# Startup and stage-boundary overlap: split constant load, prefetch of the next input group, activation-table warm-up, and buffer zeroing spread over engines and stages

A Trainium2 kernel in raw Bass, reviewed for correctness before it was run.

## The reference

~~~python
import numpy as np
import jax
import jax.numpy as jnp
def _softmax(x, axis=-1):
    return jax.nn.softmax(x, axis=axis)
def _gelu(x):
    return jax.nn.gelu(x, approximate=True)
def _silu(x):
    return jax.nn.silu(x)
def _sigmoid(x):
    return jax.nn.sigmoid(x)
def _layernorm(x, axis=-1, eps=1e-05):
    m = jnp.mean(x, axis=axis, keepdims=True)
    v = jnp.var(x, axis=axis, keepdims=True)
    return (x - m) / jnp.sqrt(v + eps)
def _scatter_add(tgt, idx, src, axis=0):
    return tgt.at[idx].add(src)
def _segment_sum(src, seg, n):
    return jax.ops.segment_sum(src, seg, n)
kernel_name = 'mk_conv_preact_d4_conv_nhwc64_r2_331e58'
def setup_inputs(seed: int=0):
    np.random.seed(seed)
    _w = jnp.asarray
    def _rec_inputs():
        import jax
        import jax.numpy as jnp
        _gk = jax.random.key(seed)
        x = -0.000125 + 0.9999 * jax.random.normal(jax.random.fold_in(_gk, 1), (8, 128, 128, 32), jnp.float32)
        return x
    x = _rec_inputs()
    def _L0_conv_setup():
        import jax, jax.numpy as jnp
        import numpy as np
        DIM, MULTI = (32, 4)
        B, H, W = (8, 128, 128)
        def _gelu(t):
            return jax.nn.gelu(t, approximate=False)
        key = jax.random.key(seed)
        k0, k1, k2, k3 = jax.random.split(key, 4)
        x = jax.random.normal(k0, (B, H, W, DIM), dtype=jnp.float32)
        w1 = jax.random.normal(k1, (DIM, MULTI), dtype=jnp.float32)
        wg = jax.random.normal(k2, (MULTI, DIM, DIM), dtype=jnp.float32) / np.float32(np.sqrt(DIM))
        w2 = jax.random.normal(k3, (DIM, MULTI), dtype=jnp.float32) / np.float32(np.sqrt(MULTI))
        return {'x': x, 'w1': w1, 'wg': wg, 'w2': w2}
    _L0_conv_all = _L0_conv_setup()
    _L0_conv_in = {k: v for k, v in _L0_conv_all.items() if k in ('w1', 'wg', 'w2')}
    del _L0_conv_all
    def _L1_conv_setup():
        import jax, jax.numpy as jnp
        import numpy as np
        from jax import lax
        def make_fir_kernel():
            k1 = np.array([1.0, 3.0, 3.0, 1.0], np.float32)
            k2 = np.outer(k1, k1)
            k2 /= np.sum(np.abs(k2))
            return k2.astype(np.float32)
        key = jax.random.key(seed)
        x = jax.random.normal(key, (16, 128, 128, 32), dtype=jnp.float32)
        kernel = jnp.asarray(make_fir_kernel())
        return {'x': x, 'kernel': kernel}
    _L1_conv_all = _L1_conv_setup()
    _L1_conv_in = {k: v for k, v in _L1_conv_all.items() if k in ('kernel',)}
    del _L1_conv_all
    def _L2_conv_setup():
        import jax, jax.numpy as jnp
        import numpy as np
        DIM = 32
        OUT_DIM = 32
        HEADS = 4
        WS = 8
        N = WS * WS
        QK_OUT = N * HEADS + OUT_DIM
        key = jax.random.key(seed)
        k1, k2, k3 = jax.random.split(key, 3)
        x = jax.random.normal(k1, (8, 128, 128, DIM), dtype=jnp.float32)
        W_qk = jax.random.normal(k2, (QK_OUT, DIM), dtype=jnp.float32) * (1.0 / np.sqrt(DIM))
        b_qk = jax.random.normal(k3, (QK_OUT,), dtype=jnp.float32) * 0.01
        temperature = jnp.full((HEADS,), 1.0 / np.sqrt(DIM), dtype=jnp.float32)
        return {'x': x, 'W_qk': W_qk, 'b_qk': b_qk, 'temperature': temperature}
    _L2_conv_all = _L2_conv_setup()
    _L2_conv_in = {k: v for k, v in _L2_conv_all.items() if k in ('W_qk', 'b_qk', 'temperature')}
    del _L2_conv_all
    def _L3_conv_setup():
        import jax, jax.numpy as jnp
        import numpy as np
        BN_EPS = 0.001
        LEAKY_ALPHA = 0.3
        K = 3
        S = 1
        key = jax.random.key(seed)
        k1, k2 = jax.random.split(key)
        B, H, W, C = (16, 64, 64, 32)
        inputs = jax.random.normal(k1, (B, H, W, C), dtype=jnp.float32)
        W1 = jax.random.normal(k2, (C, K * K), dtype=jnp.float32) * (1.0 / np.sqrt(C))
        b1 = jnp.zeros((K * K,), dtype=jnp.float32)
        gamma = jnp.ones((C,), dtype=jnp.float32)
        beta = jnp.zeros((C,), dtype=jnp.float32)
        return {'inputs': inputs, 'W1': W1, 'b1': b1, 'gamma': gamma, 'beta': beta}
    _L3_conv_all = _L3_conv_setup()
    _L3_conv_in = {k: v for k, v in _L3_conv_all.items() if k in ('W1', 'b1', 'gamma', 'beta')}
    del _L3_conv_all
    return {'x': x, 'L0_conv_w1': _L0_conv_in['w1'], 'L0_conv_wg': _L0_conv_in['wg'], 'L0_conv_w2': _L0_conv_in['w2'], 'L1_conv_kernel': _L1_conv_in['kernel'], 'L2_conv_W_qk': _L2_conv_in['W_qk'], 'L2_conv_b_qk': _L2_conv_in['b_qk'], 'L2_conv_temperature': _L2_conv_in['temperature'], 'L3_conv_W1': _L3_conv_in['W1'], 'L3_conv_b1': _L3_conv_in['b1'], 'L3_conv_gamma': _L3_conv_in['gamma'], 'L3_conv_beta': _L3_conv_in['beta']}
def reference(x, L0_conv_w1, L0_conv_wg, L0_conv_w2, L1_conv_kernel, L2_conv_W_qk, L2_conv_b_qk, L2_conv_temperature, L3_conv_W1, L3_conv_b1, L3_conv_gamma, L3_conv_beta):
    import jax
    import jax.numpy as jnp
    def _L0_conv_ref(x, w1, wg, w2):
        import jax, jax.numpy as jnp
        import numpy as np
        DIM, MULTI = (32, 4)
        B, H, W = (8, 128, 128)
        def _gelu(t):
            return jax.nn.gelu(t, approximate=False)
        y = _gelu(x[..., :, None] * w1)
        z = _gelu(jnp.einsum('bhwim,moi->bhwmo', y, wg))
        out = jnp.einsum('bhwmc,cm->bhwc', z, w2)
        return out
    def _L1_conv_ref(x, kernel):
        import jax, jax.numpy as jnp
        import numpy as np
        from jax import lax
        def make_fir_kernel():
            k1 = np.array([1.0, 3.0, 3.0, 1.0], np.float32)
            k2 = np.outer(k1, k1)
            k2 /= np.sum(np.abs(k2))
            return k2.astype(np.float32)
        C = x.shape[-1]
        xp = jnp.pad(x, ((0, 0), (1, 2), (1, 2), (0, 0)))
        w = jnp.tile(kernel[:, :, None, None], (1, 1, 1, C))
        out = lax.conv_general_dilated(xp, w, window_strides=(1, 1), padding='VALID', dimension_numbers=('NHWC', 'HWIO', 'NHWC'), feature_group_count=C)
        return out
    def _L2_conv_ref(x, W_qk, b_qk, temperature):
        import jax, jax.numpy as jnp
        import numpy as np
        DIM = 32
        OUT_DIM = 32
        HEADS = 4
        WS = 8
        N = WS * WS
        QK_OUT = N * HEADS + OUT_DIM
        B, H, W, _ = x.shape
        qk = jnp.einsum('bhwc,oc->bhwo', x, W_qk) + b_qk
        pad_h = -H % WS
        pad_w = -W % WS
        qk = jnp.pad(qk, ((0, 0), (0, pad_h), (0, pad_w), (0, 0)))
        Hp, Wp = (H + pad_h, W + pad_w)
        H1, W1 = (Hp // WS, Wp // WS)
        ck = OUT_DIM // HEADS
        q = qk[..., :N * HEADS]
        k = qk[..., N * HEADS:]
        q = q.reshape(B, WS, H1, WS, W1, HEADS, N)
        q = q.transpose(0, 2, 4, 5, 6, 1, 3).reshape(B, H1, W1, HEADS, N, WS * WS)
        k = k.reshape(B, WS, H1, WS, W1, HEADS, ck)
        k = k.transpose(0, 2, 4, 5, 6, 1, 3).reshape(B, H1, W1, HEADS, ck, WS * WS)
        attn = jnp.einsum('bxyhcp,bxyhdp->bxyhcd', q, k)
        attn = attn * temperature[None, None, None, :, None, None]
        out = attn.reshape(B, H1, W1, HEADS, WS, WS, ck)
        out = out.transpose(0, 3, 6, 1, 4, 2, 5).reshape(B, HEADS * ck, H1 * WS, W1 * WS)
        out = out[:, :, :H, :W]
        return out.transpose(0, 2, 3, 1)
    def _L3_conv_ref(inputs, W1, b1, gamma, beta):
        import jax, jax.numpy as jnp
        import numpy as np
        BN_EPS = 0.001
        LEAKY_ALPHA = 0.3
        K = 3
        S = 1
        B, H, W, C = inputs.shape
        nH = (H - K) // S + 1
        nW = (W - K) // S + 1
        ci = jnp.arange(nH) * S + K // 2
        cj = jnp.arange(nW) * S + K // 2
        centers = inputs[:, ci][:, :, cj]
        kernel = centers @ W1 + b1
        kernel = kernel.reshape(B, nH, nW, K, K, 1)
        hi = jnp.arange(nH)[:, None] * S + jnp.arange(K)[None, :]
        wi = jnp.arange(nW)[:, None] * S + jnp.arange(K)[None, :]
        patches = inputs[:, hi]
        patches = patches[:, :, :, wi]
        patches = patches.transpose(0, 1, 3, 2, 4, 5)
        weighted = patches * kernel
        yout = jnp.zeros_like(inputs).at[:, hi[:, None, :, None], wi[None, :, None, :], :].add(weighted)
        mean = jnp.mean(yout, axis=(0, 1, 2))
        var = jnp.var(yout, axis=(0, 1, 2))
        yn = (yout - mean) * jax.lax.rsqrt(var + BN_EPS) * gamma + beta
        return jnp.where(yn >= 0, yn, LEAKY_ALPHA * yn)
    def _gn(v, G=32, eps=1e-05):
        B_, H_, W_, C_ = v.shape
        g = v.reshape(B_, H_, W_, G, C_ // G)
        m = jnp.mean(g, axis=(1, 2, 4), keepdims=True)
        s = jnp.var(g, axis=(1, 2, 4), keepdims=True)
        return ((g - m) / jnp.sqrt(s + eps)).reshape(v.shape)
    def _ln_c(v, eps=1e-06):
        m = jnp.mean(v, axis=-1, keepdims=True)
        s = jnp.var(v, axis=-1, keepdims=True)
        return (v - m) / jnp.sqrt(s + eps)
    def _ln_t(v, eps=1e-05):
        m = jnp.mean(v, axis=-1, keepdims=True)
        s = jnp.var(v, axis=-1, keepdims=True)
        return (v - m) / jnp.sqrt(s + eps)
    def _to_tokens(v):
        B_, H_, W_, C_ = v.shape
        return v.reshape(B_, H_ * W_, C_)
    def _from_tokens(t, like):
        return t.reshape(like.shape)
    x = x + _L0_conv_ref(_gn(x), L0_conv_w1, L0_conv_wg, L0_conv_w2)
    x = x + _L1_conv_ref(_gn(x), L1_conv_kernel)
    x = x + _L2_conv_ref(_gn(x), L2_conv_W_qk, L2_conv_b_qk, L2_conv_temperature)
    x = x + _L3_conv_ref(_gn(x), L3_conv_W1, L3_conv_b1, L3_conv_gamma, L3_conv_beta)
    return x
_drawn_inputs = setup_inputs
def setup_inputs(seed=0):
    import zlib
    import numpy as np
    out = dict(_drawn_inputs(seed))
    spreads = {'L2_conv_temperature': (0.1767766922712326, 0.2),
     'L3_conv_b1': (0.0, 0.8),
     'L3_conv_gamma': (1.0, 0.2),
     'L3_conv_beta': (0.0, 0.1)}
    factors = {'L2_conv_b_qk': 7.649}
    for name, (base, spread) in spreads.items():
        noise = np.random.default_rng([zlib.crc32(name.encode()), seed]).standard_normal(out[name].shape)
        drawn = base * np.exp(spread * noise) if base else spread * noise
        out[name] = jnp.asarray(drawn.astype(out[name].dtype))
    for name, factor in factors.items():
        out[name] = (out[name] * factor).astype(out[name].dtype)
    return out
~~~

## The kernel before

This version passed the check below.

Parts that the change does not touch are left out, as marked.

~~~python
import numpy as np
import concourse.bass as bass
from concourse import mybir
from contextlib import ExitStack
P = 128
B, H, W, C = 8, 128, 128, 32
G = P // C
NS = B // G
PIX = W * H
MULTI = 4
HEADS, WS = 4, 8
CK = C // HEADS
NWIN = W // WS
N = WS * WS
TAPS = 4
OW, OH = 5, 13
PW, PH = OW + TAPS - 1, OH + TAPS - 1
STRIPS = -(-W // OW)
PATCHES = -(-H // OH)
HPAD = OH * PATCHES + TAPS - 1
LAST_W = W - OW * (STRIPS - 1)
COLS = 96
K9 = 9
BANK = 512
CHUNK = 4 * BANK
RING = 2
DEEP = 4
ROWS = 8
GN_EPS, BN_EPS, LEAKY = 1e-5, 1e-3, 0.3
FIELDS = [
    ("ident", P), ("wg", MULTI * G * C), ("w2", MULTI), ("fir", COLS), ("wk", P), ("temp", P), ("bk", P),
    ("wq", HEADS * N), ("bq", N), ("bkc", 1), ("tempc", 1), ("w9", COLS), ("b9", G * K9),
    ("shift", 3 * P), ("mean8", P), ("w1", MULTI), ("gamma", 1), ("beta", 1), ("gn_eps", 1), ("bn_eps", 1),
    ("root", 1), ("minus", 1),
# ... lines 35 to 39 left out
NCONST = _n
def build(nc, x, consts, choose, out):
    fp32 = mybir.dt.float32
    ALU = mybir.AluOpType
    ACT = mybir.ActivationFunctionType
    ds = bass.ds
    ctx = ExitStack()
    with ctx:
        def sb(name, cols):
            return ctx.enter_context(nc.sbuf_tensor(name, [P, cols], fp32))
        def sem(name):
            return ctx.enter_context(nc.semaphore(name))
        X = sb("X", NS * PIX)
        cst = sb("cst", NCONST)
        ST = sb("ST", NS * 4 * H)
        MW = NWIN * NWIN * (C + 1)
        work = sb("work", MW + 7168)
        stats = sb("stats", 64 * 6)
        mv = sb("mv", 2)
        co = sb("co", 16)
        l0s = sb("l0s", 2 * MULTI)
        ksum = sb("ksum", NWIN * NWIN)
        vall = sb("vall", 4 * NS)
        bns = sb("bns", 16)
        ps = ctx.enter_context(nc.psum_tensor("ps", [P, 8, BANK], fp32))
        X3 = X[:, :].rearrange("p (w h) -> p w h", h=H)
        X5 = X[:, :].rearrange("p (b w h) -> p b w h", w=W // 4, h=H)
        X4 = X[:, :].rearrange("p (j w h) -> p j w h", w=NWIN, h=H)
        def c(name, rows=slice(0, P)):
            a, n = AT[name]
            return cst[rows, a:a + n]
        ident = c("ident")
        wg = c("wg").rearrange("p (m n) -> p m n", m=MULTI)
        wq = c("wq").rearrange("p (h n) -> p h n", h=HEADS)
# ... lines 74 to 76 left out
        def columns(s, w):
            return X5[:, ds(s * 4, 4), ds(w, 1), :].rearrange("p b o h -> p (b o) h")
        def rows4(v):
            return v.rearrange("p (b h) -> p b h", b=4)
# ... lines 81 to 86 left out
        LOADS, LW = 4, 8
        stage, _e = part(0, [LOADS, G, LW * C])
        lined, _ = part(_e, [RING, LW, G, C])
        yb, _e = part(0, [DEEP, CHUNK])
        zb, _e = part(_e, [RING, CHUNK])
        acc, _ = part(_e, [CHUNK])
        strip, _e = part(0, [DEEP, HPAD, PW])
        patch, _ = part(_e, [RING, PATCHES, P])
        mall, _e0 = part(0, [NWIN, NWIN, C + 1])
        xn, _e = part(_e0, [RING, NWIN, WS, WS])
        xw, _e = part(_e, [RING, 4, P])
        kh, _e = part(_e, [RING, 4, G, P])
        mh, _e = part(_e0, [RING, NWIN, G, C])
        rs, _e = part(_e, [RING, 4, P])
        qb, _ = part(_e, [RING, NWIN // 2, WS, WS])
        T, _e = part(0, [W + 2, G * K9])
        xc, _e = part(_e, [DEEP, BANK])
        s_rows, _e = part(_e, [W * G])
        sel, _e = part(_e, [W // 4, P])
        vb, _ = part(_e, [DEEP, BANK])
        row, _o = part(0, [ROWS, BANK])
        assert _o <= (W + 2) * G * K9
        ob, _ = part(_e, [RING, G, 4, 4, C])
        ring_sems = {}
        def rsem(name, owner, ring=RING):
            s = sem(name)
            ring_sems.setdefault(owner, []).append((s, ring))
            return s
        def after(n, ring=RING):
            return n + 1 + ring
        def slot(n):
            return n + 1
        s_const = sem("consts_loaded")
        s_wk = sem("wk_scaled")
        s_stage = sem("stage_ended")
        s_passed = sem("wait_passed")
        s_load = [sem(f"chunk_loaded{u}") for u in range(LOADS)]
        s_lined = sem("chunk_lined_up")
        s_in = sem("bank_transposed")
        s_inst = sem("bank_measured")
        s_bank = sem("bank_copied")
        s_aggr = sem("moments_ready")
        s_pool = sem("pool_step")
        s_y = sem("y_ready")
        s_zp = sem("z_projected")
        s_zs = rsem("z_ready", "act")
        s_x1 = rsem("z_added", "dve")
        s_strip = sem("strip_ready")
        s_zero = sem("buffers_zeroed")
        s_pt = sem("patches_transposed")
        s_pc = rsem("patches_copied", "act")
        s_cv = sem("half_filtered")
        s_x2 = rsem("x2_written", "dve")
        s_xn = sem("windows_normalised")
        s_wt = sem("windows_projected")
        s_xw = rsem("xw_ready", "act")
        s_kh = rsem("kh_ready", "dve")
        s_m = rsem("m_summed", "pe")
        s_mc = rsem("m_copied", "act")
        s_sp = sem("sums_projected")
        s_qb = sem("query_bias_ready")
        s_xb = rsem("query_bias_added", "dve")
# ... lines 149 to 170 left out
        STAGES = 9
        UNITS = PIX // CHUNK * MULTI
        ENG = 5
        def alone(eng):
            eng.sem_inc(s_passed, 1)
        def stage_end(eng, s, k):
            eng.drain().then_inc(s_stage, 1)
            eng.wait_ge(s_stage, s * (STAGES * ENG) + (k + 1) * ENG)
            alone(eng)
        def start_rings(eng, owner):
            for s, ring in ring_sems.get(owner, []):
                eng.sem_inc(s, ring)
        def spread_s(s, n, bank):
            return nc.tensor.matmul(ps[:, bank, :], sel[:, n, :], ST[:, ds(s * (4 * H), 4 * H)], start=True, stop=True)
        block = ctx.enter_context(nc.Block())
        @block.sync
        def _(sp):
            sp.dma_start(cst[:, :], consts[:, :]).then_inc(s_const, 16)
            with sp.Fori(0, NS) as s:
                def load(n, u):
                    sp.dma_start(stage[:, u, :, :],
                                 x[ds(s * G, G), :, ds(n * LW, LW), :].rearrange("g h w c -> h g (w c)")
                                 ).then_inc(s_load[u], 16)
                for u in range(LOADS):
                    load(u, u)
                with sp.Fori(1, W // LW // LOADS) as i:
                    for u in range(LOADS):
                        sp.wait_ge(s_lined, s * 16 + i * 4 + (u - 3))
                        alone(sp)
                        load(i * LOADS + u, u)
                for k in range(STAGES):
                    if k == 5:
                        sp.dma_start(sel[:, :, :], choose[:, :, :]).then_inc(s_sel, 16)
                    stage_end(sp, s, k)
            with sp.Fori(0, NS) as s:
                with sp.Fori(0, 4) as i:
                    for u in range(RING):
                        sp.wait_ge(s_fe, after(s * 32 + i * 8 + (4 * u + 3), DEEP))
                        for g in range(G):
                            o = out.rearrange("i h (b w) c -> h i b (w c)", b=4)
                            o = o[:, ds(s * G + g, 1), :, ds(i * (8 * C) + 4 * C * u, 4 * C)].rearrange("h a b w -> h (a b) w")
                            sp.dma_start(o, ob[:, u, g, :, :, :].rearrange("p b w c -> p b (w c)")).then_inc(s_out[u], 16)
            for u in range(RING):
                sp.wait_ge(s_out[u], NS * 4 * 64 + 64)
        @block.tensor
        def _(pe):
            start_rings(pe, "pe")
            pe.sem_inc(s_in, 2 * RING)
            pe.sem_inc(s_cv, 2 * RING)
            pe.sem_inc(s_r, 2 * RING)
            pe.wait_ge(s_const, 16)
            with pe.Fori(0, NS) as s:
                with pe.Fori(0, W // LW // LOADS) as i:
                    for u in range(LOADS):
                        pe.wait_ge(s_lined, s * 16 + i * 4 + (u + 1))
                        for b in range(2):
                            pe.wait_ge(s_bank, s * 32 + i * 8 + (2 * u + b + 1))
                            for w in range(4):
                                last = pe.transpose(ps[:, 2 * u + b, w * H:(w + 1) * H],
                                                    lined[:, u % 2, 4 * b + w, :, :].rearrange("p g c -> p (g c)"), ident)
                            last.then_inc(s_in, 1)
                stage_end(pe, s, 0)
                with pe.Fori(0, PIX // CHUNK) as i:
                    for m in range(MULTI):
# ... lines 235 to 237 left out
                        for b in range(4):
                            last = pe.matmul(ps[:, 4 * (m % 2) + b, :], wg[:, m, :], yb[:, m, b * BANK:(b + 1) * BANK],
                                             start=True, stop=True)
                        last.then_inc(s_zp, 1)
                stage_end(pe, s, 1)
                def to_patches(t, u):
                    pe.wait_ge(s_strip, s * STRIPS + t + 1)
                    pe.wait_ge(s_pc, slot(s * STRIPS + t))
                    for k in range(PATCHES):
                        at = 3 * BANK * (u % 2) + k * P
                        last = pe.transpose(ps[:, at // BANK, at % BANK:at % BANK + P],
                                            strip[:, u, OH * k:OH * k + PH, :].rearrange("p h w -> p (h w)"), ident)
                    last.then_inc(s_pt, 1)
                def filtered(t, u):
# ... lines 252 to 268 left out
                def project(w1, n, xu, hf):
# ... lines 270 to 273 left out
                    pe.wait_ge(s_kh, slot(nn))
                    for what, bank in ((ident, 0), (c("wk"), 2)):
                        for pp in range(4):
                            h1 = 2 * (4 * hf + pp)
# ... lines 278 to 358 left out
                stage_end(pe, s, 5)
                for k in range(K9):
                    ki, kj = divmod(k, 3)
                    mvg = T[:, 2 - kj:2 - kj + W, :].rearrange("p w (g k) -> p w g k", k=K9)[:, :, :, k]
                    last = pe.matmul(ps[:, 7, :], shift[:, ki, :], mvg, start=(k == 0), stop=(k == K9 - 1))
                last.then_inc(s_sm, 1)
                pe.wait_ge(s_ss, s + 1)
                for b in range(4):
                    last = pe.transpose(ps[:, 6, b * H:b * H + H], s_rows[:, b * P:b * P + P], ident)
                last.then_inc(s_sm, 1)
                stage_end(pe, s, 6)
# ... lines 370 to 375 left out
            pe.wait_ge(s_g, 2)
            pe.matmul(ps[:, DEEP, 0:NS], c("mean8"), bns[:, 0:2], start=True, stop=True).then_inc(s_g, 1)
            pe.wait_ge(s_g, 7)
            pe.matmul(ps[:, DEEP + 1, 0:NS], c("mean8"), bns[:, 4:6], start=True, stop=True).then_inc(s_g, 1)
            with pe.Fori(0, NS) as s:
                def out_s(n):
                    pe.wait_ge(s_fv, slot(s * 32 + n))
                    spread_s(s, n, n % DEEP).then_inc(s_fc, 1)
                def out_t(n):
# ... lines 385 to 387 left out
                    for w in range(4):
                        last = pe.transpose(ps[:, DEEP + n % DEEP, w * P:w * P + P], row[:, n % ROWS, w * H:w * H + H],
                                            ident)
                    last.then_inc(s_ft, 1)
                for n in range(DEEP + 1):
                    out_s(n)
                for n in range(32):
                    if n + DEEP + 1 < 32:
                        out_s(n + DEEP + 1)
                    out_t(n)
        @block.scalar
        def _(act):
            start_rings(act, "act")
            act.sem_inc(s_bank, 8)
            act.sem_inc(s_out[0], 64)
            act.sem_inc(s_out[1], 64)
            with act.Fori(0, NS) as s:
                with act.Fori(0, 4) as i:
                    for b in range(8):
                        act.wait_ge(s_inst, s * 32 + i * 8 + b + 1)
                        act.activation(X[:, ds(s * PIX + i * 8 * BANK + b * BANK, BANK)], ps[:, b, :], ACT.Copy
                                       ).then_inc(s_bank, 1)
                stage_end(act, s, 0)
                def gelu_y(i, m):
                    act.activation(yb[:, m, :], X[:, ds(s * PIX + i * CHUNK, CHUNK)], ACT.Gelu,
                                   scale=l0s[:, m:m + 1], bias=l0s[:, MULTI + m:MULTI + m + 1]).then_inc(s_y, 1)
                def gelu_z(i, m):
                    k = s * UNITS + i * MULTI + m
                    act.wait_ge(s_zp, k + 1)
                    act.wait_ge(s_x1, slot(k))
                    act.activation(zb[:, m % 2, :], ps[:, 4 * (m % 2):4 * (m % 2) + 4, :].rearrange("p a b -> p (a b)"),
                                   ACT.Gelu).then_inc(s_zs, 1)
                gelu_y(0, 0)
                gelu_y(0, 1)
                with act.Fori(0, PIX // CHUNK - 1) as i:
# ... lines 423 to 445 left out
                def copy_m(n, u):
                    nn = s * 32 + n
                    act.wait_ge(s_m, after(nn))
                    src = ps[:, 4 + u, :].rearrange("p (a b) -> p a b", b=N)[:, :, 0:C + 1]
                    dst = work[:, ds(n * (8 * (C + 1)), 8 * (C + 1))].rearrange("p (a b) -> p a b", b=C + 1)
                    act.activation(dst, src, ACT.Copy).then_inc(s_mc, 1)
                copy_xw(0, 0)
# ... lines 453 to 459 left out
                stage_end(act, s, 3)
                def spread_m(w1, u):
                    act.wait_ge(s_r, s * 32 + w1 * 2 + 2)
                    for g in range(G):
                        src = work[C * g:C * g + C, ds(w1 * (NWIN * (C + 1)), NWIN * (C + 1))
                                   ].rearrange("p (a b) -> p a b", b=C + 1)[:, :, 0:C]
                        last = act.activation(mh[C * g:C * g + C, u, :, g, :], src, ACT.Copy)
                    last.then_inc(s_mh, 1)
                def copy_r(n, u):
                    nn = s * 32 + n
                    act.wait_ge(s_r, after(nn) + RING)
                    act.wait_ge(s_xt, slot(nn))
                    act.activation(rs[:, u, :, :].rearrange("p a b -> p (a b)"), ps[:, u, :], ACT.Copy
                                   ).then_inc(s_rc, 1)
                act.wait_ge(s_zero, s * 3 + 3)
                spread_m(0, 0)
                with act.Fori(0, 7) as i:
                    for u in range(2):
                        w1 = i * 2 + u
                        spread_m(w1 + 1, 1 - u)
                        copy_r(w1 * 2, 0)
                        copy_r(w1 * 2 + 1, 1)
                spread_m(15, 1)
                for n in range(28, 32):
                    copy_r(n, n % 2)
                stage_end(act, s, 4)
                with act.Fori(0, 8) as i:
                    for u in range(DEEP):
                        nn = s * 32 + i * DEEP + u
                        act.wait_ge(s_tp, slot(nn))
                        act.activation(xc[:, u, :], X[:, ds(s * PIX + i * (DEEP * BANK) + u * BANK, BANK)], ACT.Identity,
                                       scale=rstd, bias=nmr).then_inc(s_xc, 1)
                for k in range(5, STAGES):
                    stage_end(act, s, k)
            for s in range(NS):
# ... lines 495 to 505 left out
                LEAD = 4
                for n in range(LEAD):
                    norm(n, n)
                with act.Fori(0, 3) as i:
                    for j in range(8):
                        norm(i * 8 + (j + LEAD), (j + LEAD) % ROWS)
                        lay(i * 8 + j, j % 4, j // 4, i)
                for j in range(8):
                    if j + LEAD < 8:
                        norm(24 + j + LEAD, j + LEAD)
                    lay(24 + j, j % 4, j // 4, 3)
        @block.vector
        def _(dve):
            start_rings(dve, "dve")
            dve.wait_ge(s_const, 16)
            dve.tensor_tensor(c("wk"), c("wk"), c("temp"), ALU.mult)
            dve.scalar_tensor_tensor(c("bkc"), c("bkc"), float(N), c("tempc"), ALU.mult, ALU.mult)
            dve.tensor_tensor(c("bk"), c("bk"), c("temp"), ALU.mult).then_inc(s_wk, 1)
            dve.wait_ge(s_wk, 1)
            with dve.Fori(0, NS) as s:
                def measure(i, u):
                    for b in range(2 * u, 2 * u + 2):
                        dve.wait_ge(s_in, after(s * 32 + i * 8 + b) + RING)
                        dve.bn_stats(stats[:, ds(i * 48 + 6 * b, 6)], ps[:, b, :]).then_inc(s_inst, 1)
                def moments(n):
                    dve.drain()
                    dve.bn_aggr(mv[:, :], stats[:, 0:6 * n]).then_inc(s_aggr, 1)
                with dve.Fori(0, 4) as i:
                    for u in range(LOADS):
                        dve.wait_ge(s_load[u], s * 64 + i * 16 + 16)
                        dve.wait_ge(s_in, s * 32 + i * 8 + (2 * u + 2))
                        dve.tensor_copy(lined[:, u % 2, :, :, :],
                                        stage[:, u, :, :].rearrange("p g (w c) -> p w g c", c=C)).then_inc(s_lined, 1)
                        if u:
                            measure(i, u - 1)
                    measure(i, LOADS - 1)
                moments(32)
                stage_end(dve, s, 0)
                with dve.Fori(0, PIX // CHUNK) as i:
                    x_in = X[:, ds(s * PIX + i * CHUNK, CHUNK)]
                    for m in range(MULTI):
                        k = s * UNITS + i * MULTI + m
                        dve.wait_ge(s_zs, after(k))
                        dve.wait_ge(s_x1, slot(k) + 1)
                        dve.scalar_tensor_tensor(acc if m < MULTI - 1 else x_in, zb[:, m % 2, :],
                                                 c("w2")[:, m:m + 1], acc if m else x_in, ALU.mult, ALU.add
                                                 ).then_inc(s_x1, 1)
                    dve.wait_ge(s_x1, after(k))
                    alone(dve)
                    for b in range(4):
                        dve.bn_stats(stats[:, ds(i * 24 + 6 * b, 6)], X[:, ds(s * PIX + i * CHUNK + b * BANK, BANK)])
                moments(32)
                stage_end(dve, s, 1)
                def norm_strip(t, u, lo, hi):
                    o = strip[:, u, 1:1 + H, lo:hi].rearrange("p h w -> p w h")
                    dve.tensor_scalar(o, X3[:, ds(s * W + t * OW + (lo - 1), hi - lo), :], rstd, nmr,
                                      ALU.mult, ALU.add).then_inc(s_strip, 1)
                half = OH * PATCHES // 2
                def add_filtered(t, u, ow):
                    nn = s * (2 * STRIPS) + t * 2
                    w0 = s * W + t * OW
                    for hf in range(2):
                        dve.wait_ge(s_cv, after(nn + hf) + RING)
                        rows = ((0, 5),) if hf == 0 else ((0, 4), (4, 5))
                        for k0, k1 in rows:
# ... lines 571 to 573 left out
                            src = src.rearrange("p k (w h) -> p w k h", h=OH)[:, :, :, 0:nh]
                            v = X3[:, ds(w0, ow), h0:h0 + nk * nh].rearrange("p w (k h) -> p w k h", h=nh)
                            last = dve.tensor_tensor(v, v, src, ALU.add)
                        last.then_inc(s_x2, 1)
                def measure_x2(t, ow):
# ... lines 579 to 581 left out
                    for hf, (a, b) in enumerate(((0, half), (half, H))):
                        dve.bn_stats(stats[:, ds(t * 12 + 6 * hf, 6)], X3[:, ds(w0, ow), a:b])
                dve.wait_ge(s_zero, s * 3 + 1)
                norm_strip(0, 0, 1, PW)
                for t in range(1, DEEP - 1):
# ... lines 587 to 593 left out
                for t in range(peeled, STRIPS):
# ... lines 595 to 599 left out
                    if nxt == STRIPS - 1:
                        dve.memset(strip[:, nxt % DEEP, 1:1 + H, LAST_W + 1:PW], 0.0)
                        norm_strip(nxt, nxt % DEEP, 0, LAST_W + 1)
                    measure_x2(t, ow)
                moments(2 * STRIPS)
                stage_end(dve, s, 2)
                def norm_windows(w1, u):
                    dve.tensor_scalar(xn[:, u, :, :, :].rearrange("p h j i -> p j i h"),
                                      X4[:, ds(s * 8, 8), ds(w1, 1), :].rearrange("p j a (i h) -> p (j a) i h", i=WS),
                                      rstd, nmr, ALU.mult, ALU.add).then_inc(s_xn, 1)
                def keys(n, u):
                    nn = s * 32 + n
                    dve.wait_ge(s_wt, nn + 1)
                    dve.wait_ge(s_m, slot(nn))
                    for hp in range(2):
                        rows = slice(N * hp, N * hp + N)
                        k_in = ps[rows, 2 + u, :].rearrange("p (a g d) -> p a g d", a=4, g=G)
                        bias = c("bk", rows).rearrange("p (o g d) -> p o g d", o=1, g=G).broadcast_to([N, 4, G, C])
                        o = kh[rows, u, :, :, N * hp:N * hp + C]
                        last = dve.tensor_tensor(o, k_in, bias, ALU.add)
                    last.then_inc(s_kh, 1)
                dve.wait_ge(s_zero, s * 3 + 2)
                norm_windows(0, 0)
                norm_windows(1, 1)
                with dve.Fori(0, 7) as i:
                    for u in range(2):
                        w1 = i * 2 + u
                        keys(w1 * 2, 0)
                        keys(w1 * 2 + 1, 1)
                        norm_windows(w1 + 2, u)
                for n in range(28, 32):
                    keys(n, n % 2)
                dve.wait_ge(s_sp, s + 1)
                dve.tensor_scalar(ksum[:, :], ps[:, 6, 0:NWIN * NWIN], c("bkc"), None, ALU.add)
                stage_end(dve, s, 3)
                with dve.Fori(0, 16) as i:
                    def half_windows(hf):
                        return X3[:, ds(s * W + i * WS, WS), 64 * hf:64 * hf + 64]
                    def measure_x3(hf):
                        dve.wait_ge(s_x3, after(s * 32 + i * 2 + hf))
                        alone(dve)
                        dve.bn_stats(stats[:, ds(i * 12 + 6 * hf, 6)], half_windows(hf))
                    def windows(hf):
                        return half_windows(hf).rearrange("p j (q i) -> p j q i", i=WS)
                    for hf in range(2):
                        dve.wait_ge(s_qb, s * 32 + i * 2 + (hf + 1))
                        dve.tensor_tensor(windows(hf), windows(hf), qb[:, hf, :, :, :].rearrange("p q j i -> p j q i"),
                                          ALU.add).then_inc(s_xb, 1)
                    for hf in range(2):
                        nn = s * 32 + i * 2 + hf
                        dve.wait_ge(s_xt, after(nn))
                        dve.wait_ge(s_xb, after(nn))
                        src = ps[:, 2 + hf, :].rearrange("p (q j i) -> p j q i", j=WS, i=WS)
                        dve.tensor_tensor(windows(hf), windows(hf), src, ALU.add).then_inc(s_x3, 1)
                    measure_x3(0)
                    measure_x3(1)
                moments(32)
                stage_end(dve, s, 4)
                with dve.Fori(0, 8) as i:
                    for u in range(DEEP):
                        nn = s * 32 + i * DEEP + u
                        dve.wait_ge(s_tp, after(nn, DEEP))
                        o = T[:, ds(i * (4 * DEEP) + 4 * u + 1, 4), :]
                        bias = c("b9").rearrange("p (o n) -> p o n", o=1).broadcast_to([P, 4, G * K9])
                        src = ps[:, u, 0:4 * COLS].rearrange("p (w n) -> p w n", n=COLS)[:, :, 0:G * K9]
                        dve.tensor_tensor(o, src, bias, ALU.add).then_inc(s_td, 1)
                dve.drain()
                dve.memset(T[:, 0:2, :], 0.0)
                dve.memset(T[:, W:W + 2, :], 0.0)
# ... lines 669 to 671 left out
                dve.wait_ge(s_sm, s * 2 + 2)
                dve.tensor_copy(ST[:, ds(s * (4 * H), 4 * H)], ps[:, 6, :])
                stage_end(dve, s, 6)
                with dve.Fori(0, 8) as i:
                    def measure_v(u):
                        dve.wait_ge(s_v, after(s * 32 + i * DEEP + u, DEEP))
                        alone(dve)
                        dve.bn_stats(stats[:, ds(i * (6 * DEEP) + 6 * u, 6)], vb[:, u, :])
                    for u in range(DEEP):
                        dve.wait_ge(s_sc, s * 32 + i * DEEP + (u + 1))
                        dve.scalar_tensor_tensor(rows4(vb[:, u, :]), columns(s, i * DEEP + u), minus_mean,
                                                 rows4(ps[:, u, :]), ALU.add, ALU.mult).then_inc(s_v, 1)
                        if u:
                            measure_v(u - 1)
                    measure_v(DEEP - 1)
                moments(32)
                stage_end(dve, s, 7)
                dve.tensor_copy(vall[:, ds(s * 4, 2)], mv[:, :])
                dve.tensor_copy(vall[:, ds(s * 4 + 2, 1)], rstd)
                dve.tensor_copy(vall[:, ds(s * 4 + 3, 1)], minus_mean)
                stage_end(dve, s, 8)
            dve.wait_ge(s_g, 3)
            va = vall[:, :].rearrange("p (s k) -> p k s", k=4)
            steps = [3]
            def step(ins):
                ins.then_inc(s_g, 1)
                steps[0] += 1
                dve.wait_ge(s_g, steps[0])
            step(dve.tensor_reduce(bns[:, 8:9], ps[:, DEEP, 0:NS], mybir.AxisListType.X, ALU.add))
            step(dve.tensor_scalar(bns[:, 4:6], bns[:, 0:2], bns[:, 8:9], None, ALU.subtract))
            step(dve.tensor_tensor(bns[:, 4:6], bns[:, 4:6], bns[:, 4:6], ALU.mult))
            dve.tensor_tensor(bns[:, 4:6], bns[:, 4:6], bns[:, 2:4], ALU.add).then_inc(s_g, 1)
            dve.wait_ge(s_g, 8)
            steps[0] = 8
            step(dve.tensor_reduce(bns[:, 9:10], ps[:, DEEP + 1, 0:NS], mybir.AxisListType.X, ALU.add))
            dve.wait_ge(s_g, 11)
            steps[0] = 11
            step(dve.tensor_tensor(bns[:, 11:12], bns[:, 10:11], c("gamma"), ALU.mult))
            step(dve.tensor_tensor(bns[:, 12:14], va[:, 2, :], bns[:, 11:12].broadcast_to([P, 2]), ALU.mult))
            step(dve.tensor_tensor(bns[:, 14:15], bns[:, 8:9], bns[:, 11:12], ALU.mult))
            step(dve.tensor_tensor(bns[:, 15:16], c("beta"), bns[:, 14:15], ALU.subtract))
            for s in range(NS):
                def scaled(n, u):
                    dve.wait_ge(s_fc, n + (s * 32 + 1))
                    dve.wait_ge(s_ft, slot(n + s * 32))
                    dve.scalar_tensor_tensor(rows4(row[:, u, :]), columns(s, n), vall[:, 4 * s + 3:4 * s + 4],
                                             rows4(ps[:, u % DEEP, :]), ALU.add, ALU.mult).then_inc(s_fv, 1)
                def leaky(n, u):
                    dve.wait_ge(s_fy, n + (s * 32 + 1))
                    dve.scalar_tensor_tensor(row[:, u, :], row[:, u, :], LEAKY, row[:, u, :], ALU.mult, ALU.max
                                             ).then_inc(s_fl, 1)
                scaled(0, 0)
                scaled(1, 1)
                with dve.Fori(0, 32 // ROWS - 1) as i:
                    for u in range(ROWS):
                        scaled(i * ROWS + (u + 2), (u + 2) % ROWS)
                        leaky(i * ROWS + u, u)
                for n in range(32 - ROWS, 32):
                    if n + 2 < 32:
                        scaled(n + 2, (n + 2) % ROWS)
                    leaky(n, n % ROWS)
        @block.gpsimd
        def _(pool):
            start_rings(pool, "pool")
            pool.wait_ge(s_const, 16)
            PS = 18
            with pool.Fori(0, NS) as s:
                cnt = [0]
                def step(ins):
                    cnt[0] += 1
                    ins.then_inc(s_pool, 1)
                    pool.wait_ge(s_pool, s * PS + cnt[0])
                    alone(pool)
                def coefficients(k):
                    pool.wait_ge(s_aggr, s * 5 + k + 1)
                    step(pool.tensor_tensor(ve, mv[:, 1:2], c("gn_eps"), ALU.add))
                    step(pool.tensor_tensor(rstd, ve, c("root"), ALU.pow))
                    step(pool.tensor_tensor(minus_mean, mv[:, 0:1], c("minus"), ALU.mult))
                    step(pool.tensor_tensor(nmr, minus_mean, rstd, ALU.mult))
                coefficients(0)
                step(pool.tensor_tensor(l0s[:, 0:MULTI], c("w1"), rstd.broadcast_to([P, MULTI]), ALU.mult))
                step(pool.tensor_tensor(l0s[:, MULTI:2 * MULTI], c("w1"), nmr.broadcast_to([P, MULTI]), ALU.mult))
                stage_end(pool, s, 0)
                coefficients(1)
                stage_end(pool, s, 1)
                pool.memset(strip[:, :, :, :], 0.0).then_inc(s_zero, 1)
                coefficients(2)
                stage_end(pool, s, 2)
                pool.memset(kh[:, :, :, :, :], 0.0)
                pool.drain()
                for hp in range(2):
                    last = pool.memset(kh[N * hp:N * hp + N, :, :, :, N * hp + C:N * hp + C + 1], 1.0)
                last.then_inc(s_zero, 1)
                stage_end(pool, s, 3)
                pool.memset(mh[:, :, :, :, :], 0.0).then_inc(s_zero, 1)
                with pool.Fori(0, NWIN) as w1:
                    for hf in range(2):
                        half = NWIN // 2
                        pool.wait_ge(s_xb, slot(s * 32 + w1 * 2 + hf))
                        pool.tensor_tensor(
                            qb[:, hf, :, :, :].rearrange("p q j i -> p q (j i)"),
                            c("bq").rearrange("p (o n) -> p o n", o=1).broadcast_to([P, half, N]),
                            ksum[:, ds(w1 * NWIN + hf * half, half)].rearrange("p (q o) -> p q o", o=1
                                                                               ).broadcast_to([P, half, N]),
                            ALU.mult).then_inc(s_qb, 1)
                coefficients(3)
                assert cnt[0] == PS
                stage_end(pool, s, 4)
                stage_end(pool, s, 5)
# ... lines 781 to 783 left out
            va = vall[:, :].rearrange("p (s k) -> p k s", k=4)
            pool.tensor_tensor(bns[:, 0:2], va[:, 0, :], va[:, 2, :], ALU.mult).then_inc(s_g, 1)
            pool.tensor_tensor(bns[:, 2:4], va[:, 1, :], va[:, 2, :], ALU.mult)
            pool.drain()
            pool.tensor_tensor(bns[:, 2:4], bns[:, 2:4], va[:, 2, :], ALU.mult).then_inc(s_g, 1)
            pool.wait_ge(s_g, 9)
            pool.tensor_tensor(bns[:, 10:11], bns[:, 9:10], c("bn_eps"), ALU.add).then_inc(s_g, 1)
            pool.wait_ge(s_g, 10)
            pool.tensor_tensor(bns[:, 10:11], bns[:, 10:11], c("root"), ALU.pow).then_inc(s_g, 1)
            with pool.Fori(0, NS) as s:
                with pool.Fori(0, 32 // ROWS) as i:
                    for u in range(ROWS):
                        n = i * ROWS + u
                        pool.wait_ge(s_fl, s * 32 + i * ROWS + (u + 1))
                        pool.tensor_tensor(rows4(row[:, u, :]), columns(s, n), rows4(row[:, u, :]), ALU.add
                                           ).then_inc(s_fo, 1)
def constants(w1, wg, w2, fir, W_qk, b_qk, temperature, W9, b9, gamma, beta):
    t = np.zeros((P, NCONST), np.float32)
    def put(name, a):
        at, n = AT[name]
        t[:, at:at + n] = np.asarray(a, np.float32).reshape(P, n)
    put("ident", np.eye(P))
    a = np.zeros((G, C, MULTI, G, C), np.float32)
    for j in range(G):
        a[j, :, :, j] = wg.transpose(2, 0, 1)
    put("wg", a)
    put("w2", np.tile(w2, (G, 1)))
# ... lines 811 to 816 left out
    for g in range(G):
        a[g, :, g] = W_qk[N * HEADS:].T
    put("wk", a)
    heads = np.repeat(temperature, CK)
    put("temp", np.broadcast_to(np.tile(heads, G), (P, P)))
    put("bk", np.broadcast_to(np.tile(b_qk[N * HEADS:], G), (P, P)))
    put("bkc", np.tile(b_qk[N * HEADS:], G))
    put("tempc", np.tile(heads, G))
# ... lines 825 to 827 left out
    put("bq", np.tile(np.repeat(bq, CK, axis=0), (G, 1)))
# ... lines 829 to 832 left out
    put("b9", np.broadcast_to(np.tile(b9, G), (P, G * K9)))
# ... lines 834 to 838 left out
    put("mean8", np.tile(np.eye(C), (G, G)) / B)
    put("w1", np.tile(w1, (G, 1)))
    put("gamma", np.tile(gamma, G))
    put("beta", np.tile(beta, G))
# ... lines 843 to 845 left out
def kernel(x, L0_conv_w1, L0_conv_wg, L0_conv_w2, L1_conv_kernel, L2_conv_W_qk, L2_conv_b_qk, L2_conv_temperature,
# ... lines 847 to 858 left out
    ins = [nc.dram_tensor(k, a.shape, mybir.dt.float32, kind="ExternalInput").ap() for k, a in arrays.items()]
    out = nc.dram_tensor("out", (B, H, W, C), mybir.dt.float32, kind="ExternalOutput").ap()
# ... lines 861 to 863 left out
~~~

## The change

The change shortens idle time at the start and between stages. The identity matrix is loaded on its own semaphore, so transposes can begin before the remaining constants arrive, and the next group's first input chunks are fetched during stage 7. A dummy Gelu pulls the activation table in before stage 1. Constant scaling moves to the Pool engine, only the padding of `strip` is zeroed, `kh` is zeroed one stage earlier, and the zeroing of `mh` is divided so that the first `spread_m` can start on a half cleared by the Vector engine.

~~~diff
--- before.py
+++ after.py
@@ -57,8 +57,9 @@
         stats = sb("stats", 64 * 6)
         mv = sb("mv", 2)
         co = sb("co", 16)
         l0s = sb("l0s", 2 * MULTI)
+        warm = sb("warm", 2)
         ksum = sb("ksum", NWIN * NWIN)
         vall = sb("vall", 4 * NS)
         bns = sb("bns", 16)
         ps = ctx.enter_context(nc.psum_tensor("ps", [P, 8, BANK], fp32))
@@ -104,9 +105,9 @@
         s_rows, _e = part(_e, [W * G])
         sel, _e = part(_e, [W // 4, P])
         vb, _ = part(_e, [DEEP, BANK])
         row, _o = part(0, [ROWS, BANK])
-        assert _o <= (W + 2) * G * K9
+        assert _o <= (W + 2) * G * K9 and LOADS * G * LW * C <= (W + 2) * G * K9 + DEEP * BANK
         ob, _ = part(_e, [RING, G, 4, 4, C])
         ring_sems = {}
         def rsem(name, owner, ring=RING):
             s = sem(name)
@@ -116,9 +117,10 @@
             return n + 1 + ring
         def slot(n):
             return n + 1
         s_const = sem("consts_loaded")
-        s_wk = sem("wk_scaled")
+        s_ident = sem("ident_loaded")
+        s_warm = sem("warm_set")
         s_stage = sem("stage_ended")
         s_passed = sem("wait_passed")
         s_load = [sem(f"chunk_loaded{u}") for u in range(LOADS)]
         s_lined = sem("chunk_lined_up")
@@ -132,8 +134,9 @@
         s_zs = rsem("z_ready", "act")
         s_x1 = rsem("z_added", "dve")
         s_strip = sem("strip_ready")
         s_zero = sem("buffers_zeroed")
+        s_zero0 = sem("first_buffer_zeroed")
         s_pt = sem("patches_transposed")
         s_pc = rsem("patches_copied", "act")
         s_cv = sem("half_filtered")
         s_x2 = rsem("x2_written", "dve")
@@ -184,25 +187,30 @@
             return nc.tensor.matmul(ps[:, bank, :], sel[:, n, :], ST[:, ds(s * (4 * H), 4 * H)], start=True, stop=True)
         block = ctx.enter_context(nc.Block())
         @block.sync
         def _(sp):
-            sp.dma_start(cst[:, :], consts[:, :]).then_inc(s_const, 16)
-            with sp.Fori(0, NS) as s:
-                def load(n, u):
-                    sp.dma_start(stage[:, u, :, :],
-                                 x[ds(s * G, G), :, ds(n * LW, LW), :].rearrange("g h w c -> h g (w c)")
-                                 ).then_inc(s_load[u], 16)
-                for u in range(LOADS):
-                    load(u, u)
+            def load(s, n, u):
+                sp.dma_start(stage[:, u, :, :],
+                             x[s * G:s * G + G, :, ds(n * LW, LW), :].rearrange("g h w c -> h g (w c)")
+                             ).then_inc(s_load[u], 16)
+            sp.dma_start(ident, consts[:, 0:P]).then_inc(s_ident, 16)
+            for u in range(LOADS):
+                load(0, u, u)
+            sp.dma_start(cst[:, P:NCONST], consts[:, P:NCONST]).then_inc(s_const, 16)
+            for s in range(NS):
                 with sp.Fori(1, W // LW // LOADS) as i:
                     for u in range(LOADS):
-                        sp.wait_ge(s_lined, s * 16 + i * 4 + (u - 3))
+                        sp.wait_ge(s_lined, i * 4 + (s * 16 + u - 3))
                         alone(sp)
-                        load(i * LOADS + u, u)
+                        load(s, i * LOADS + u, u)
                 for k in range(STAGES):
                     if k == 5:
                         sp.dma_start(sel[:, :, :], choose[:, :, :]).then_inc(s_sel, 16)
-                    stage_end(sp, s, k)
+                    if k == 7 and s + 1 < NS:
+                        for u in range(LOADS):
+                            load(s + 1, u, u)
+                    sp.drain().then_inc(s_stage, 1)
+                    sp.wait_ge(s_stage, s * (STAGES * ENG) + (k + 1) * ENG)
             with sp.Fori(0, NS) as s:
                 with sp.Fori(0, 4) as i:
                     for u in range(RING):
                         sp.wait_ge(s_fe, after(s * 32 + i * 8 + (4 * u + 3), DEEP))
@@ -217,9 +225,9 @@
             start_rings(pe, "pe")
             pe.sem_inc(s_in, 2 * RING)
             pe.sem_inc(s_cv, 2 * RING)
             pe.sem_inc(s_r, 2 * RING)
-            pe.wait_ge(s_const, 16)
+            pe.wait_ge(s_ident, 16)
             with pe.Fori(0, NS) as s:
                 with pe.Fori(0, W // LW // LOADS) as i:
                     for u in range(LOADS):
                         pe.wait_ge(s_lined, s * 16 + i * 4 + (u + 1))
@@ -398,16 +406,18 @@
         @block.scalar
         def _(act):
             start_rings(act, "act")
             act.sem_inc(s_bank, 8)
+            act.wait_ge(s_warm, 1)
             act.sem_inc(s_out[0], 64)
             act.sem_inc(s_out[1], 64)
             with act.Fori(0, NS) as s:
                 with act.Fori(0, 4) as i:
                     for b in range(8):
                         act.wait_ge(s_inst, s * 32 + i * 8 + b + 1)
                         act.activation(X[:, ds(s * PIX + i * 8 * BANK + b * BANK, BANK)], ps[:, b, :], ACT.Copy
                                        ).then_inc(s_bank, 1)
+                act.activation(warm[:, 1:2], warm[:, 0:1], ACT.Gelu)
                 stage_end(act, s, 0)
                 def gelu_y(i, m):
                     act.activation(yb[:, m, :], X[:, ds(s * PIX + i * CHUNK, CHUNK)], ACT.Gelu,
                                    scale=l0s[:, m:m + 1], bias=l0s[:, MULTI + m:MULTI + m + 1]).then_inc(s_y, 1)
@@ -470,10 +480,11 @@
                     act.wait_ge(s_r, after(nn) + RING)
                     act.wait_ge(s_xt, slot(nn))
                     act.activation(rs[:, u, :, :].rearrange("p a b -> p (a b)"), ps[:, u, :], ACT.Copy
                                    ).then_inc(s_rc, 1)
+                act.wait_ge(s_zero0, s + 1)
+                spread_m(0, 0)
                 act.wait_ge(s_zero, s * 3 + 3)
-                spread_m(0, 0)
                 with act.Fori(0, 7) as i:
                     for u in range(2):
                         w1 = i * 2 + u
                         spread_m(w1 + 1, 1 - u)
@@ -516,13 +527,8 @@
                     lay(24 + j, j % 4, j // 4, 3)
         @block.vector
         def _(dve):
             start_rings(dve, "dve")
-            dve.wait_ge(s_const, 16)
-            dve.tensor_tensor(c("wk"), c("wk"), c("temp"), ALU.mult)
-            dve.scalar_tensor_tensor(c("bkc"), c("bkc"), float(N), c("tempc"), ALU.mult, ALU.mult)
-            dve.tensor_tensor(c("bk"), c("bk"), c("temp"), ALU.mult).then_inc(s_wk, 1)
-            dve.wait_ge(s_wk, 1)
             with dve.Fori(0, NS) as s:
                 def measure(i, u):
                     for b in range(2 * u, 2 * u + 2):
                         dve.wait_ge(s_in, after(s * 32 + i * 8 + b) + RING)
@@ -629,10 +635,12 @@
                         norm_windows(w1 + 2, u)
                 for n in range(28, 32):
                     keys(n, n % 2)
                 dve.wait_ge(s_sp, s + 1)
-                dve.tensor_scalar(ksum[:, :], ps[:, 6, 0:NWIN * NWIN], c("bkc"), None, ALU.add)
+                dve.scalar_tensor_tensor(ksum[:, :], c("bkc").broadcast_to([P, NWIN * NWIN]), float(N),
+                                         ps[:, 6, 0:NWIN * NWIN], ALU.mult, ALU.add)
                 stage_end(dve, s, 3)
+                dve.memset(mh[:, 0, :, :, :], 0.0).then_inc(s_zero0, 1)
                 with dve.Fori(0, 16) as i:
                     def half_windows(hf):
                         return X3[:, ds(s * W + i * WS, WS), 64 * hf:64 * hf + 64]
                     def measure_x3(hf):
@@ -731,10 +739,13 @@
                         scaled(n + 2, (n + 2) % ROWS)
                     leaky(n, n % ROWS)
         @block.gpsimd
         def _(pool):
-            start_rings(pool, "pool")
+            pool.memset(warm[:, :], 0.0).then_inc(s_warm, 1)
             pool.wait_ge(s_const, 16)
+            pool.tensor_tensor(c("wk"), c("wk"), c("temp"), ALU.mult)
+            pool.tensor_tensor(c("bk"), c("bk"), c("temp"), ALU.mult)
+            pool.tensor_tensor(c("bkc"), c("bkc"), c("tempc"), ALU.mult)
             PS = 18
             with pool.Fori(0, NS) as s:
                 cnt = [0]
                 def step(ins):
@@ -753,17 +764,20 @@
                 step(pool.tensor_tensor(l0s[:, MULTI:2 * MULTI], c("w1"), nmr.broadcast_to([P, MULTI]), ALU.mult))
                 stage_end(pool, s, 0)
                 coefficients(1)
                 stage_end(pool, s, 1)
-                pool.memset(strip[:, :, :, :], 0.0).then_inc(s_zero, 1)
-                coefficients(2)
-                stage_end(pool, s, 2)
+                pool.memset(strip[:, :, 0:1, :], 0.0)
+                pool.memset(strip[:, :, 1 + H:HPAD, :], 0.0)
+                pool.memset(strip[:, 0, :, 0:1], 0.0).then_inc(s_zero, 1)
                 pool.memset(kh[:, :, :, :, :], 0.0)
                 pool.drain()
                 for hp in range(2):
                     last = pool.memset(kh[N * hp:N * hp + N, :, :, :, N * hp + C:N * hp + C + 1], 1.0)
                 last.then_inc(s_zero, 1)
+                coefficients(2)
+                stage_end(pool, s, 2)
                 stage_end(pool, s, 3)
+                pool.memset(mh[:, 1, :, :, :], 0.0).then_inc(s_zero, 1)
                 pool.memset(mh[:, :, :, :, :], 0.0).then_inc(s_zero, 1)
                 with pool.Fori(0, NWIN) as w1:
                     for hf in range(2):
                         half = NWIN // 2
~~~

## The check

The check is the build for the chip, then a run in the instruction-level simulator with its race detector on. The run must end, and the outputs must be finite and agree with the reference within bounds. The ways it can end:

A. it passes
B. a data race: two accesses to the same memory (SBUF, PSUM or DRAM) that nothing orders, a PSUM bank conflict among them
C. a semaphore race: a wait that different increments can meet, or an increment or clear that is not ordered with a wait and can change what the wait sees
D. deadlock or hang: instructions wait on each other for ever, whether the build finds the cycle, the simulator stops, or the run times out
E. NaN or inf turns up in an output or on the way
F. wrong values: finite, but they differ from the reference by more than the check allows
G. a read of memory that was never written or still holds another tile's data, or an access out of bounds
H. the build refuses the kernel: no space, an operand or instruction that the hardware rules do not allow, or a check of the builder such as low-precision accumulation
I. the chip stops the program with an error

## The review, before the run

**Zeroing of `mh` (least trusted).** In stage 4 three engines write this buffer.
- The Vector engine runs `dve.memset(mh[:, 0, :, :, :], 0.0).then_inc(s_zero0, 1)`.
- ScalarE waits `s_zero0 >= s + 1` and runs `spread_m(0, 0)`, which writes the diagonal blocks of `mh[:, 0]`.
- Pool runs the new `pool.memset(mh[:, 1, :, :, :], 0.0).then_inc(s_zero, 1)`. The old `pool.memset(mh[:, :, :, :, :], 0.0).then_inc(s_zero, 1)` is still there directly after it.

The full memset covers half 0 again. The last common point of the three engines is `stage_end(…, 3)`, so nothing orders Pool's full memset against the Vector memset of half 0. Nothing orders it against ScalarE's writes in `spread_m(0, 0)` either, because the only zeroing that call waits for is the one behind `s_zero0`. Half 0 is 16·4·32 = 2048 columns. Pool clears 2048 columns of half 1 first and then 4096 more, so the second memset is likely to run while ScalarE fills half 0. If it lands late it erases values that PE is about to read.

**`s_zero` counts.** Pool now increments four times per `s`: strip, `kh`, `mh[:, 1]`, full `mh`. The waits still assume three: `s * 3 + 1`, `+ 2`, `+ 3`.
- At s = 0, ScalarE's wait for 3 is met by the `mh[:, 1]` memset. `spread_m(1, 1)` is then also unordered with the full memset.
- At s = 1, the wait for 4 is already met by the fourth increment of s = 0. The strip padding is no longer protected before PE transposes it.
- At s = 1, the wait for 6 is met by the `kh` increment.
- All increments come from Pool in program order and every wait is `>=`. Nothing hangs, and this is not competing increments.

**Strip padding.** Row 0, rows 129..132 and column 0 of buffer 0 are what `norm_strip(0, 0, 1, PW)` leaves unwritten, so the values are covered. The first and third memsets overlap at one element of buffer 0 with no drain between them. The `kh` pair does have a drain, so this is a smaller doubt of the same kind.

**`kh` zeroed in stage 2.** `kh` lies at columns 11520..15616, while `strip` and `patch` end at 6816. There is no overlap.

**Prefetch.** `load(s + 1, u, u)` is issued after `stage_end` 6 and writes columns 0..4096. `T` (0..4680) was last read in stage 6. Stage 7 uses `sel` from 7240 and `vb` after it. `s_load[u]` reaches 64 in s = 0 and 80 after the prefetch, matching `s * 64 + i * 16 + 16`. The `s_lined` wait is the old formula with `s` as a Python number.

**Sync engine's stage end.** It still drains, increments once and waits for the same count; only the extra `s_passed` increment is gone.

**Constants.** In stage 0 PE needs only `ident`, covered by `s_ident`. Outside Pool, every other constant is used after `stage_end` 0, which Pool reaches only after `s_const`, its three multiplies and a drain.

**Rings.** The Pool ring start is dropped. No visible Pool-incremented semaphore (`s_qb`, `s_fo`, `s_pool`, `s_zero`, `s_g` among them) is waited on with a ring offset.

**Warm-up.** `warm` is written by Pool, ordered by `s_warm`, and holds zeros. Gelu of zero is finite and nobody reads the result.

**`ksum`.** `(bkc·tempc)·64 + ps` equals the old expression, since 64 is a power of two. It has one SBUF and one PSUM tensor input, which is allowed.

The earliest certain fault is in stage 4 of the first group, on `mh[:, 0]`. The race detector should report unordered writes before any output comparison.

Chances: A 2%, B 91%, C 2%, D 1%, E 0.5%, F 2%, G 0.5%, H 0.5%, I 0.5%.

Forecast: B

## The result

The version failed with a data race.

~~~text
RaceCondition: Single-core race (core 0)
WRITE(work) without proper synchronization with prior op WRITE(work) which is Pool instruction #20, but this WRITE is only synchronized with Pool instructions through #19.
Prior Instruction I-4286 :  PL Memset out=[dt.float32@work_set:[[15616, 128], [1064, 4], [1, 8]]] mode=Const constant=0 
Current Instruction I-4288 :  PL Memset out=[dt.float32@work_set:[[15616, 128], [8, 133]]] mode=Const constant=0  update:S[buffers_zeroed]++1
~~~

## The repair

A later version passed the same check. Against the failing version:

~~~diff
--- before.py
+++ after.py
@@ -761,29 +761,29 @@
                     step(pool.tensor_tensor(nmr, minus_mean, rstd, ALU.mult))
                 coefficients(0)
                 step(pool.tensor_tensor(l0s[:, 0:MULTI], c("w1"), rstd.broadcast_to([P, MULTI]), ALU.mult))
                 step(pool.tensor_tensor(l0s[:, MULTI:2 * MULTI], c("w1"), nmr.broadcast_to([P, MULTI]), ALU.mult))
                 stage_end(pool, s, 0)
                 coefficients(1)
                 stage_end(pool, s, 1)
                 pool.memset(strip[:, :, 0:1, :], 0.0)
                 pool.memset(strip[:, :, 1 + H:HPAD, :], 0.0)
-                pool.memset(strip[:, 0, :, 0:1], 0.0).then_inc(s_zero, 1)
+                pool.memset(strip[:, 0, 1:1 + H, 0:1], 0.0).then_inc(s_zero, 1)
                 pool.memset(kh[:, :, :, :, :], 0.0)
                 pool.drain()
                 for hp in range(2):
                     last = pool.memset(kh[N * hp:N * hp + N, :, :, :, N * hp + C:N * hp + C + 1], 1.0)
                 last.then_inc(s_zero, 1)
+                pool.drain()
                 coefficients(2)
                 stage_end(pool, s, 2)
                 stage_end(pool, s, 3)
                 pool.memset(mh[:, 1, :, :, :], 0.0).then_inc(s_zero, 1)
-                pool.memset(mh[:, :, :, :, :], 0.0).then_inc(s_zero, 1)
                 with pool.Fori(0, NWIN) as w1:
                     for hf in range(2):
                         half = NWIN // 2
                         pool.wait_ge(s_xb, slot(s * 32 + w1 * 2 + hf))
                         pool.tensor_tensor(
                             qb[:, hf, :, :, :].rearrange("p q j i -> p q (j i)"),
                             c("bq").rearrange("p (o n) -> p o n", o=1).broadcast_to([P, half, N]),
                             ksum[:, ds(w1 * NWIN + hf * half, half)].rearrange("p (q o) -> p q o", o=1
                                                                                ).broadcast_to([P, half, N]),
~~~

## Which parts matter

Each of these was run through the same check:

- only the part of the repair at lines 770 to 770 (from `pool.memset(strip[:, 0, :, 0:1], 0.0).then_inc(s_zero, 1)`) of the failing version: failed with a data race ("RaceCondition: Serialization hazard (Pool instruction with Q7 core 0 writing SBUF partitions 64-79 then Pool instruction with Q7 core 4 writing SBUF partitions 64-79): the earlier instruction is Pool instruction #25 and engine Pool is only synchronized with Pool instructions through #23 when the current instruction issues; two Q7 cores both reading, or both writing, the same 16 SBUF partitions at the same time can corrupt data and hang the Pool engine (seen on trn2 hardware). Make the Pool engine wait for the earlier instruction's completion before it is")
- only the part of the repair at lines 776 to 776 (from `coefficients(2)`) of the failing version: failed with a data race, as before
- only the part of the repair at lines 780 to 780 (from `pool.memset(mh[:, :, :, :, :], 0.0).then_inc(s_zero, 1)`) of the failing version: failed with a data race, as before
- the repair without its part at lines 770 to 770 (from `pool.memset(strip[:, 0, :, 0:1], 0.0).then_inc(s_zero, 1)`) of the failing version: failed with a data race, as before
- the repair without its part at lines 776 to 776 (from `coefficients(2)`) of the failing version: failed with a data race ("RaceCondition: Serialization hazard (Pool instruction with Q7 core 0 writing SBUF partitions 64-79 then Pool instruction with Q7 core 4 writing SBUF partitions 64-79): the earlier instruction is Pool instruction #25 and engine Pool is only synchronized with Pool instructions through #23 when the current instruction issues; two Q7 cores both reading, or both writing, the same 16 SBUF partitions at the same time can corrupt data and hang the Pool engine (seen on trn2 hardware). Make the Pool engine wait for the earlier instruction's completion before it is")
- the repair without its part at lines 780 to 780 (from `pool.memset(mh[:, :, :, :, :], 0.0).then_inc(s_zero, 1)`) of the failing version: failed with a data race, as before

## Why

The tool stopped in Pool's zeroing of the `strip` padding. The failing version replaced one whole-buffer memset with three:

- `pool.memset(strip[:, :, 0:1, :], 0.0)` clears row 0 of all four buffers. With HPAD = 133 and PW = 8, one buffer is 1064 columns. This is the message's prior write `[[15616, 128], [1064, 4], [1, 8]]`.
- `pool.memset(strip[:, :, 1 + H:HPAD, :], 0.0)` clears rows 129 to 132.
- `pool.memset(strip[:, 0, :, 0:1], 0.0).then_inc(s_zero, 1)` clears column 0 of buffer 0 over all 133 rows. This is the current write `[8, 133]`.

The third overlaps the first at row 0, column 0 of buffer 0. It also overlaps the second at four elements, rows 129 to 132. No drain or wait stands between them. The current write is therefore ordered only behind Pool #19, while the prior write is #20. That is the printed race.

The repair writes `strip[:, 0, 1:1 + H, 0:1]`. The three regions are then disjoint and cover the same padding. With this part alone the strip race is gone and a second fault appears, so the part removes the first report. It cures the overlap itself, although every write there stores 0.0.

The second fault is a Pool serialization hazard. The failing version moved `coefficients(2)` to directly after the two memsets that set 1.0 in `kh`. With N = 64, the `hp = 1` memset starts at partition 64, which matches "Q7 core 0 writing SBUF partitions 64-79". Counting from the first strip memset as #20 gives #21 and #22 for the other strip memsets, #23 for the `kh` zeroing, and #24 and #25 for the two memsets of ones, if drains carry no number. The existing `pool.drain()` then explains "through #23". The message is cut before it names the later instruction. The next Pool work in the code is `coefficients(2)`, whose operations span all 128 partitions. Its `pool.wait_ge(s_aggr, ...)` waits for the Vector engine, not for Pool. In the kernel before the change the memsets of ones were followed by `stage_end(pool, s, 3)`, which drains. The added `pool.drain()` restores that order. The repair without it fails with exactly this hazard.

The third fault is the leftover `pool.memset(mh[:, :, :, :, :], 0.0).then_inc(s_zero, 1)`. It rewrites half 1 with no drain after the memset directly before it, and it clears half 0 again with no order against the Vector engine's `dve.memset(mh[:, 0, :, :, :], 0.0)` or ScalarE's `spread_m(0, 0)`. It also makes four `s_zero` increments per group, while the waits use `s * 3 + 1`, `+ 2` and `+ 3`. So ScalarE's wait in the first group can be met before the full memset is done, and the first strip wait of the second group is met early. Deleting the line removes all of these problems. The repair without this deletion still fails with a data race.

All three parts are needed: each leave-one-out run fails, and no part passes alone. The parts at lines 776 and 780, run alone, leave the strip overlap in place.

The split constant load, the prefetch in stage 7, the Gelu warm-up, the scaling on Pool and the `ksum` rewrite all remain in the version that passed. They have nothing to do with the failure.

Not settled: the message of the run that keeps the `mh` line is not printed, so which pair of accesses it reported is not shown. The group in which the first race arose is not counted out here.

## On a chip

The reported strip overlap would probably leave correct bytes, because by the code both memsets store 0.0 over all 128 partitions. The hazard after the `kh` memset could do harm: the tool's message says that such pairs can corrupt data and hang the Pool engine, seen on trn2 hardware. By the code, the leftover `mh` memset could erase values that ScalarE had already written; no run above was on a chip.

## The review in hindsight

The letter was right, and the review found two of the three places. Its main argument on `mh` stands by the code, and the run that keeps that line still fails with a data race, though the pair it reported is not printed. The review did not mention that the full memset also overlaps Pool's own memset of half 1 with no drain between. The count of four `s_zero` increments against waits for three was also correct.

The order of the faults was wrong. The review said "The earliest certain fault is in stage 4 of the first group", yet it had already seen the strip overlap and called it "a smaller doubt of the same kind". That overlap comes earlier in Pool's code and has no drain between the writes, as the review itself noted. Equal values and a small area do not excuse two unordered writes from the race detector. The overlap was also larger than stated: rows 129 to 132 of column 0 meet the second memset.

The third place was missed. Under "`kh` zeroed in stage 2" the review compared only column ranges and concluded "There is no overlap". It did not ask what Pool runs next. The diff puts `coefficients(2)` directly after the memset that starts at partition 64, with no drain, where the old code had `stage_end(pool, s, 3)`.

## What to carry to other kernels

When one memset is split into several on Pool, intersect the regions pairwise down to single elements: in the failing run the checker refused two unordered writes of the same constant. When work moves across a stage boundary, look at what drain it used to meet. The GPSIMD page of the Trainium skill says that consecutive Pool instructions do not order the cores against each other, and a memset starting at partition 64 followed by full-width work needed a drain here. When a memset is narrowed, check that the old one is gone and that increments per trip still match the multiplier in the waits.
